# A change to a kernel

A Trainium2 kernel in Tile for eight cores. Each change is traced through the code before it is run; then its result is given, and at the end why.

## The inputs

From the reference program:

~~~python
kernel_name = 'mk_decoder_preln_d1_seqx_r8_b842ea'
~~~

The reference program's inputs, by name, type and shape, before any split over the cores:

~~~text
x: bfloat16 [8, 128, 512]
ctx_4096: bfloat16 [8, 128, 512]
mask_BxSxS2_ff0: bfloat16 [8, 128, 128]
L0_attn_w1: bfloat16 [512, 512]
L0_attn_w2: bfloat16 [512, 512]
L0_attn_b2: bfloat16 [512]
L0_attn_sparse_mask: bfloat16 [512, 512]
L0_xattn_wq: bfloat16 [512, 4096]
L0_xattn_wk: bfloat16 [512, 1024]
L0_xattn_wv: bfloat16 [512, 1024]
L0_xattn_wo: bfloat16 [4096, 512]
L0_ffn_w1q: bfloat16 [1376, 128]
L0_ffn_a1: bfloat16 [2, 512]
L0_ffn_b1: bfloat16 [1376, 2]
L0_ffn_w3q: bfloat16 [1376, 128]
L0_ffn_a3: bfloat16 [2, 512]
L0_ffn_b3: bfloat16 [1376, 2]
L0_ffn_w2q: bfloat16 [512, 344]
L0_ffn_a2: bfloat16 [2, 1376]
L0_ffn_b2: bfloat16 [512, 2]
~~~

## The kernel

This version passes the check below.

~~~python
import numpy as np
import ml_dtypes
from concourse import mybir
from concourse.libnrt import PhysicalAddress
from concourse.replica_groups import get_dma_mask_from_physical, logical_to_physical_core_id
BF = mybir.dt.bfloat16
F32 = mybir.dt.float32
ACT = mybir.ActivationFunctionType
OP = mybir.AluOpType
AX = mybir.AxisListType
ET = mybir.EngineType
EPS = 1e-5
def input_shard_spec():
    ax = ("core_a", "core_b", "hbm")
    return {
        "x": (ax, None, None),
        "ctx_4096": (ax, None, None),
        "mask_BxSxS2_ff0": (ax, None, None),
        "L0_attn_w1": (None, "hbm"),
        "L0_attn_w2": (("core_a", "core_b"), None),
        "L0_attn_sparse_mask": ("hbm", ("core_a", "core_b")),
    }
def _tables():
    d, seq = 128, 128
    inv = 1.0 / 10000.0 ** (np.arange(0, d, 2, dtype=np.float64) / d)
    ang = np.arange(seq, dtype=np.float64)[:, None] * inv[None, :]
    cos = np.concatenate([np.cos(ang), np.cos(ang)], -1).T
    sin = np.concatenate([np.sin(ang), np.sin(ang)], -1).T
    sgn = np.where(np.arange(d) < 64, 1.0, -1.0)[:, None]
    s = 1.0 / np.sqrt(128.0)
    tabs = [cos, sin, cos * s, -sgn * sin * s, sgn * cos * s, sin * s]
    return np.concatenate(tabs, 1).astype(np.float32).astype(ml_dtypes.bfloat16)
def kernel(tc, ins, outs):
    nc = tc.nc
    out = outs[0]
    ropec = nc.inline_tensor(_tables(), name="rope_consts")
    identc = nc.inline_tensor(np.eye(128, dtype=np.float32).astype(ml_dtypes.bfloat16), name="ident_const")
    sync = mybir.DependencyInfo(mybir.DependencyClass.Sync, mybir.DependencyReason.DATA)
    with (
        tc.sbuf_pool(name="w", bufs=1) as wp,
        tc.sbuf_pool(name="grp", bufs=3) as gp,
        tc.sbuf_pool(name="kk", bufs=2) as kp,
        tc.psum_pool(name="psq", bufs=2) as psq,
        tc.psum_pool(name="pss", bufs=2) as pss,
        tc.psum_pool(name="pst", bufs=2) as pst,
        tc.psum_pool(name="pso", bufs=1) as pso,
        tc.psum_pool(name="psacc", bufs=1) as psacc,
        tc.manual_schedule(engines={ET.PE, ET.Activation, ET.DVE, ET.Pool, ET.SP}),
    ):
        def mm(o, l, r, start, stop):
            nc.tensor.matmul(o, lhsT=l, rhs=r, start=start, stop=stop)
        def T(shape, name, dt=BF):
            return wp.tile(shape, dt, name=name)
        identt = T([128, 128], "identt")
        ident = identt[:]
        cst = T([128, 6, 128], "cst")
        w1 = T([128, 4, 256], "w1")
        w2 = T([128, 512], "w2")
        msk = T([128, 2, 128], "msk")
        x = T([128, 512], "x")
        ctx = T([128, 512], "ctx")
        b2a = T([1, 512], "b2a")
        am = T([128, 128], "am")
        wk = [T([128, 4, 512], f"wk{i}") for i in range(2)]
        wv = [T([128, 4, 512], f"wv{i}") for i in range(2)]
        wq = [T([128, 4, 512], f"wq{g}") for g in range(8)]
        wo = [T([128, 4, 512], f"wo{g}") for g in range(8)]
        w1n = T([86, 4, 512], "w1n")
        w3n = T([86, 4, 512], "w3n")
        w2n = T([128, 4, 344], "w2n")
        a13 = T([128, 512], "a13")
        a2n = T([64, 4, 384], "a2n")
        b1f = T([1, 2752], "b1f")
        b3f = T([1, 2752], "b3f")
        b2f = T([1, 1024], "b2f")
        wqr = ins["L0_xattn_wq"].rearrange("(c p) n -> p c n", p=128)
        wor = ins["L0_xattn_wo"].rearrange("(h p) n -> p h n", p=128)
        wkr = ins["L0_xattn_wk"].rearrange("(c p) n -> p c n", p=128)
        ld = nc.sync.dma_start
        ld(out=w2[:], in_=ins["L0_attn_w2"][:, :])
        ld(out=ident, in_=identc[:, :])
        ld(out=w1[:], in_=ins["L0_attn_w1"].rearrange("(c p) s -> p c s", p=128))
        ld(out=msk[:], in_=ins["L0_attn_sparse_mask"].rearrange("(c p) t -> p c t", p=128))
        ld(out=x[:], in_=ins["x"].rearrange("o s d -> (o s) d"))
        ld(out=ctx[:], in_=ins["ctx_4096"].rearrange("o s d -> (o s) d"))
        ld(out=b2a[:], in_=ins["L0_attn_b2"].rearrange("(o d) -> o d", o=1))
        ld(out=wk[0][:], in_=wkr[:, :, :512])
        zero = T([128, 512], "zero")
        nc.vector.memset(zero[:], 0.0)
        ones = T([1, 128], "ones")
        nc.vector.memset(ones[:], 1.0)
        epst = T([128, 1], "epst", F32)
        nc.vector.memset(epst[:], EPS)
        every = T([128, 8, 256], "every")
        mine = T([128, 256], "mine")
        full = T([128, 2, 8, 256], "full")
        nc.gpsimd.memset(full[:], 0.0)
        w1T = T([128, 4, 384], "w1T")
        w3T = T([128, 4, 384], "w3T")
        w2qT = T([128, 3, 512], "w2qT")
        bT = T([128, 4, 384], "bT")
        bT3 = T([128, 4, 384], "bT3")
        b2T = T([64, 512], "b2T")
        nc.gpsimd.memset(a13[:], 0.0)
        nc.gpsimd.memset(a2n[:], 0.0)
        nc.gpsimd.memset(w1T[:, :, 344:], 0.0)
        nc.gpsimd.memset(w3T[:, :, 344:], 0.0)
        nc.gpsimd.memset(w2qT[:, 2, :], 0.0)
        nc.gpsimd.memset(b2T[:], 0.0)
        nc.gpsimd.memset(bT[:], 0.0)
        def warm(n, cols=512):
            pw = pso.tile([128, 512], F32, name="po")
            for _ in range(n):
                mm(pw[:, :cols], zero[:, :128], zero[:, :cols], True, True)
        nc.scalar.preload_act_table_set('natural_log_exp_and_others')
        warm(5)
        def ln_scale(mv, tag):
            lv = T([128, 1], f"lv{tag}", F32)
            rs = T([128, 1], f"rs{tag}", F32)
            nc.scalar.activation(lv[:], mv[:, 1:2], ACT.Ln, bias=epst[:])
            nc.scalar.activation(rs[:], lv[:], ACT.Exp, scale=-0.5)
            return rs
        def ln_apply(dst, src, mv, rs):
            nc.vector.tensor_scalar(dst, src, mv[:, 0:1], rs[:], op0=OP.subtract, op1=OP.mult)
        def transpose4(src):
            p = pst.tile([128, 4, 128], BF, name="pt")
            for c in range(4):
                nc.tensor.transpose(p[:, c, :], src[:, c * 128:(c + 1) * 128], ident)
            return p
        def bc(i, n=4):
            return cst[:, i:i + 1, :].to_broadcast([128, n, 128])
        pt = transpose4(w2)
        w2T = T([128, 4, 128], "w2T")
        nc.vector.tensor_copy(w2T[:], pt[:])
        warm(2, 256)
        sta = T([128, 6], "sta", F32)
        mva = T([128, 2], "mva", F32)
        nc.vector.bn_stats(sta[:], x[:])
        pa = pss.tile([128, 512], F32, name="ps")
        for i in range(2):
            for c in range(4):
                mm(pa[:, i * 128:(i + 1) * 128], w1[:, c, i * 128:(i + 1) * 128], w2T[:, c, :], c == 0, c == 3)
        mine_i = nc.vector.tensor_mul(mine[:], pa[:, :256], msk[:].rearrange("p c t -> p (c t)"))
        def ldw(out, in_):
            i = nc.sync.dma_start(out=out, in_=in_)
            tc.add_manual_dep(i.ins, mine_i.ins.name, sync, reason="bulk loads queue behind the exchange")
        def ldq(g):
            ldw(wq[g][:], wqr[:, :, g * 512:(g + 1) * 512])
        def ldo(g):
            ldw(wo[g][:], wor[:, g * 4:(g + 1) * 4, :])
        with tc.collective(replica_groups=[list(range(8))], shared_outs=[every[:]], sems=1) as cc:
            (recv,) = cc.sems
            inc = cc.remote_dma_broadcast_einops(every[:], mine[:], remote_sem=recv, repeat="R p f -> S p R f")
            cc.wait_inc(recv, inc, acquire=[every[:]])
        wvr = ins["L0_xattn_wv"].rearrange("(c p) n -> p c n", p=128)
        ldw(cst[:], ropec[:, :].rearrange("p (a b) -> p a b", a=6))
        ldw(wk[1][:], wkr[:, :, 512:])
        ldq(0)
        ldw(wv[0][:], wvr[:, :, :512])
        ldq(1)
        ldw(am[:], ins["mask_BxSxS2_ff0"].rearrange("o s d -> (o s) d"))
        ldq(2)
        ldw(wv[1][:], wvr[:, :, 512:])
        ldw(w1n[:], ins["L0_ffn_w1q"].rearrange("(c q k) d -> q c (k d)", c=4, k=4))
        ldq(3)
        ldo(0)
        ldq(4)
        ldw(w3n[:], ins["L0_ffn_w3q"].rearrange("(c q k) d -> q c (k d)", c=4, k=4))
        ldo(1)
        ldq(5)
        for i, nm in enumerate(("L0_ffn_a1", "L0_ffn_a3")):
            ldw(a13[64 * i:64 * i + 64:32, :], ins[nm][:, :])
        ldw(a2n[0:64:32, :, :344], ins["L0_ffn_a2"].rearrange("r (c q) -> r c q", c=4))
        ldw(b1f[:], ins["L0_ffn_b1"].rearrange("(o h) r -> o (h r)", o=1))
        ldw(b3f[:], ins["L0_ffn_b3"].rearrange("(o h) r -> o (h r)", o=1))
        ldw(b2f[:], ins["L0_ffn_b2"].rearrange("(o h) r -> o (h r)", o=1))
        ldo(2)
        ldq(6)
        ldw(w2n[:], ins["L0_ffn_w2q"].rearrange("(c p) j -> p c j", p=128))
        ldo(3)
        ldq(7)
        for g in range(4, 8):
            ldo(g)
        kr = T([128, 8, 128], "kr")
        kr2 = T([128, 8, 128], "kr2")
        def kproj(t):
            pk = psq.tile([128, 4, 128], F32, name="pq")
            for j in range(4):
                for c in range(4):
                    mm(pk[:, j, :], wk[t][:, c, j * 128:(j + 1) * 128], ctxT[:, c, :], c == 0, c == 3)
            return pk
        def krope(t, ks, kw, which):
            dst, a, b = ((kr, 2, 3), (kr2, 5, 4))[which]
            m1 = kp.tile([128, 4, 128], BF, name="m1")
            m2 = kp.tile([128, 4, 128], BF, name="m2")
            return (
                lambda e: e.tensor_mul(m1[:], ks[:], bc(a)),
                lambda e: e.tensor_mul(m2[:], kw[:], bc(b)),
                lambda e: e.tensor_add(dst[:, 4 * t:4 * t + 4, :], m1[:], m2[:]),
            )
        nc.vector.bn_aggr(mva[:], sta[:])
        rsa = ln_scale(mva, "a")
        pc = transpose4(ctx)
        ctxT = T([128, 4, 128], "ctxT")
        nc.scalar.copy(ctxT[:], pc[:])
        nc.scalar.preload_act_table_set('gelu_and_others')
        xn = T([128, 512], "xn")
        ln_apply(xn[:], x[:], mva, rsa)
        px = transpose4(xn)
        xnT = T([128, 4, 128], "xnT")
        nc.vector.tensor_copy(xnT[:], px[:])
        pk0 = kproj(0)
        ks0 = kp.tile([128, 4, 128], BF, name="ks")
        kw0 = kp.tile([128, 4, 128], BF, name="kw")
        nc.scalar.copy(ks0[:], pk0[:])
        k0a = krope(0, ks0, kw0, 0)
        k0b = krope(0, ks0, kw0, 1)
        ev = every[:].rearrange("p (q h) (i t) -> p h i q t", h=2, i=2)
        ge = T([128, 512], "ge", F32)
        x1 = T([128, 512], "x1", F32)
        py = []
        for s in range(2):
            p = pss.tile([128, 2, 128], F32, name="ps")
            py.append(p)
            mm(p[:].rearrange("p q t -> p (q t)"), ones[:], b2a[:, s * 256:s * 256 + 256], True, False)
        for s in range(2):
            p = py[s]
            for h in range(2):
                for i in range(2):
                    mm(p[:], xnT[:, 2 * h + i, :], ev[:, h, i, 2 * s:2 * s + 2], False, h == 1 and i == 1)
            nc.scalar.activation(ge[:, s * 256:s * 256 + 256], p[:].rearrange("p q t -> p (q t)"), ACT.Gelu)
        nc.scalar.preload_act_table_set('natural_log_exp_and_others')
        k0b[0](nc.gpsimd)
        stb = T([128, 2, 6], "stb", F32)
        mvb = T([128, 2], "mvb", F32)
        k0a[0](nc.vector)
        for s in range(2):
            sl = slice(s * 256, s * 256 + 256)
            nc.vector.tensor_add(x1[:, sl], ge[:, sl], x[:, sl])
            nc.vector.bn_stats(stb[:, s, :], x1[:, sl])
        nc.vector.bn_aggr(mvb[:], stb[:].rearrange("p a b -> p (a b)"))
        rsb = ln_scale(mvb, "b")
        nc.scalar.copy(kw0[0:64], pk0[64:128])
        nc.scalar.copy(kw0[64:128], pk0[0:64])
        xn1 = T([128, 512], "xn1")
        warm(3)
        pk1 = kproj(1)
        xT = T([128, 4, 128], "xT")
        px1 = pst.tile([128, 4, 128], BF, name="pt")
        for s in range(2):
            sl = slice(s * 256, s * 256 + 256)
            ln_apply(xn1[:, sl], x1[:, sl], mvb, rsb)
        warm(2)
        for c in range(4):
            nc.tensor.transpose(px1[:, c, :], xn1[:, c * 128:(c + 1) * 128], ident)
        nc.vector.tensor_copy(xT[:], px1[:])
        k0a[1](nc.vector)
        k0a[2](nc.vector)
        for f in k0b[1:]:
            f(nc.gpsimd)
        ks1 = kp.tile([128, 4, 128], BF, name="ks")
        kw1 = kp.tile([128, 4, 128], BF, name="kw")
        nc.scalar.copy(ks1[:], pk1[:])
        nc.scalar.copy(kw1[0:64], pk1[64:128])
        nc.scalar.copy(kw1[64:128], pk1[0:64])
        k1 = [*krope(1, ks1, kw1, 0), *krope(1, ks1, kw1, 1)]
        S = {}
        v = T([128, 1024], "v")
        pacc = psacc.tile([128, 512], F32, name="pacc")
        def A(g):
            pq = psq.tile([128, 4, 128], F32, name="pq")
            for j in range(4):
                for c in range(4):
                    mm(pq[:, j, :], wq[g][:, c, j * 128:(j + 1) * 128], xT[:, c, :], c == 0, c == 3)
            q = gp.tile([128, 4, 128], BF, name="q")
            nc.scalar.copy(q[:], pq[:])
            S[g, "q"] = q
            S[g, "t"] = [gp.tile([128, 4, 128], BF, name=f"t{i + 1}") for i in range(2)]
        def R(g, i):
            nc.vector.tensor_mul(S[g, "t"][i][:], S[g, "q"][:], bc(i))
        def B(g):
            t1, t2 = S[g, "t"]
            ps = pss.tile([128, 4, 128], F32, name="ps")
            mm(ps[:], ident, am[:].rearrange("p (o k) -> p o k", o=1).to_broadcast([128, 4, 128]), True, False)
            for j in range(4):
                mm(ps[:, j, :], t1[:, j, :], kr[:, g, :], False, False)
                mm(ps[:, j, :], t2[:, j, :], kr2[:, g, :], False, j == 3)
            S[g, "s"] = ps
        def X(g):
            nm = gp.tile([128, 4], F32, name="nm")
            nc.vector.tensor_reduce(nm[:], S[g, "s"][:], axis=AX.X, op=OP.max, negate=True)
            S[g, "nm"] = nm
        def E(g):
            ps, nm = S[g, "s"], S[g, "nm"]
            p = gp.tile([128, 4, 128], BF, name="p")
            rs = gp.tile([128, 4], F32, name="rs")
            for j in range(4):
                nc.scalar.activation(p[:, j, :], ps[:, j, :], ACT.Exp, bias=nm[:, j:j + 1], accum_out=rs[:, j:j + 1])
            S[g, "p"] = p, rs
        def N(g, halves=1, eng=None):
            p, rs = S[g, "p"]
            rr = gp.tile([128, 4], F32, name="rr")
            pn = gp.tile([128, 4, 128], BF, name="pn")
            n = 4 // halves
            for h in range(halves):
                js = slice(h * n, h * n + n)
                nc.vector.reciprocal(rr[:, js], rs[:, js])
                (eng or nc.gpsimd).tensor_mul(
                    pn[:, js, :], p[:, js, :],
                    rr[:, js].rearrange("p (j o) -> p j o", o=1).to_broadcast([128, n, 128]))
            S[g, "pn"] = pn
        def C(g):
            pn = S[g, "pn"]
            pp = pst.tile([128, 4, 128], BF, name="pt")
            for j in range(4):
                nc.tensor.transpose(pp[:, j, :], pn[:, j, :], ident)
            S[g, "pp"] = pp
        def P(g):
            pT = gp.tile([128, 4, 128], BF, name="pT")
            nc.vector.tensor_copy(pT[:], S[g, "pp"][:])
            S[g, "pT"] = pT
        def D(g):
            po = pso.tile([128, 4, 128], F32, name="po")
            mm(po[:], v[:, g * 128:(g + 1) * 128], S[g, "pT"][:], True, True)
            oT = gp.tile([128, 4, 128], BF, name="oT")
            nc.scalar.copy(oT[:], po[:])
            S[g, "oT"] = oT
        def O(g):
            for j in range(4):
                mm(pacc[:], S[g, "oT"][:, j, :], wo[g][:, j, :], g == 0 and j == 0, g == 6 and j == 3)
        def vproj(t):
            pv = psq.tile([128, 512], F32, name="pq")
            for c in range(4):
                mm(pv[:], ctxT[:, c, :], wv[t][:, c, :], c == 0, c == 3)
            nc.vector.tensor_copy(v[:, t * 512:(t + 1) * 512], pv[:])
        def w13(src, dst, h):
            p = pst.tile([128, 2, 4, 86], BF, name="pt")
            for c in range(2):
                for k in range(4):
                    nc.tensor.transpose(p[:, c, k, :], src[:, 2 * h + c, k * 128:(k + 1) * 128], identt[:86, :86])
            nc.vector.tensor_copy(dst[:, 2 * h:2 * h + 2, :344].rearrange("p c (q k) -> p c k q", k=4), p[:])
        def w2t(js):
            p = pst.tile([128, len(js), 4, 128], BF, name="pt")
            n = 128 if js[0] < 2 else 88
            for i, j in enumerate(js):
                for c in range(4):
                    nc.tensor.transpose(p[:n, i, c, :], w2n[:, c, j * 128:j * 128 + n], ident)
            nc.vector.tensor_copy(w2qT[:n, js[0]:js[-1] + 1, :], p[:n].rearrange("p j c o -> p j (c o)"))
        aT = T([128, 4, 128], "aT")
        a2T = T([128, 12, 64], "a2T")
        def at():
            p = transpose4(a13)
            nc.vector.tensor_copy(aT[:], p[:])
        def a2t():
            p = pst.tile([128, 12, 64], BF, name="pt")
            for i in range(12):
                ci, j = divmod(i, 3)
                nc.tensor.transpose(p[:, i, :], a2n[:, ci, j * 128:(j + 1) * 128], identt[:64, :64])
            nc.vector.tensor_copy(a2T[:], p[:])
        def lora_b(k):
            src, dst, base = ((b1f, bT, 0), (b3f, bT3, 64))[k]
            for r in range(2):
                nc.gpsimd.tensor_copy(dst[base + 32 * r:base + 32 * r + 1, :, :344], src[:].rearrange("o (c q r) -> o r c q", r=2, c=4)[:, r])
        prep = {2: lambda: w13(w1n, w1T, 0), 3: lambda: w13(w1n, w1T, 1), 4: lambda: w13(w3n, w3T, 0),
                5: lambda: w13(w3n, w3T, 1), 6: lambda: w2t([0, 1]), 7: a2t}
        A(0)
        R(0, 0)
        R(0, 1)
        vproj(0)
        k1[0](nc.gpsimd)
        for g in range(8):
            if g >= 2:
                P(g - 2)
            if g >= 1:
                N(g - 1)
            if g + 1 < 8:
                A(g + 1)
            if g >= 2:
                D(g - 2)
            if g + 1 < 8:
                R(g + 1, 0)
            B(g)
            X(g)
            E(g)
            if g + 1 < 8:
                R(g + 1, 1)
            if g in prep:
                prep[g]()
            if g == 1:
                vproj(1)
            if g >= 3:
                O(g - 3)
            if g >= 1:
                C(g - 1)
            if g < 3:
                for f in k1[2 * g + 1:2 * g + 3]:
                    f(nc.gpsimd)
            if g == 3:
                nc.gpsimd.memset(bT3[:], 0.0)
            if g in (4, 5):
                lora_b(g - 4)
            if g == 6:
                for r in range(2):
                    nc.gpsimd.tensor_copy(b2T[32 * r:32 * r + 1, :], b2f[:].rearrange("o (q r) -> o r q", r=2)[:, r])
        P(6)
        at()
        O(5)
        D(6)
        w2t([2])
        p, rs = S[7, "p"]
        rr = gp.tile([128, 4], F32, name="rr")
        pn = gp.tile([128, 4, 128], BF, name="pn")
        pT = gp.tile([128, 4, 128], BF, name="pT")
        oT = gp.tile([128, 4, 128], BF, name="oT")
        hs = [slice(0, 2), slice(2, 4)]
        for js in hs:
            nc.vector.reciprocal(rr[:, js], rs[:, js])
            nc.vector.tensor_mul(pn[:, js, :], p[:, js, :], rr[:, js].rearrange("p (j o) -> p j o", o=1).to_broadcast([128, 2, 128]))
        pps = []
        for js in hs:
            pp = pst.tile([128, 2, 128], BF, name="pt")
            for j in range(2):
                nc.tensor.transpose(pp[:, j, :], pn[:, js.start + j, :], ident)
            pps.append(pp)
        for js, pp in zip(hs, pps):
            nc.vector.tensor_copy(pT[:, js, :], pp[:])
        O(6)
        for js, cp in zip(hs, (nc.scalar.copy, nc.vector.tensor_copy)):
            po = psq.tile([128, 2, 128], F32, name="pq")
            mm(po[:], v[:, 7 * 128:], pT[:, js, :], True, True)
            cp(oT[:, js, :], po[:])
        S[7, "oT"] = oT
        x2a = T([128, 512], "x2a", F32)
        nc.vector.tensor_add(x2a[:], pacc[:], x1[:])
        x2 = T([128, 512], "x2", F32)
        stc = T([128, 2, 6], "stc", F32)
        mvc = T([128, 2], "mvc", F32)
        for s in range(2):
            sl = slice(s * 256, s * 256 + 256)
            p7 = pss.tile([128, 256], F32, name="ps")
            for j in range(4):
                mm(p7[:], S[7, "oT"][:, j, :], wo[7][:, j, sl], j == 0, j == 3)
            nc.vector.tensor_add(x2[:, sl], p7[:], x2a[:, sl])
            nc.vector.bn_stats(stc[:, s, :], x2[:, sl])
        nc.vector.bn_aggr(mvc[:], stc[:].rearrange("p a b -> p (a b)"))
        rsc = ln_scale(mvc, "c")
        nc.scalar.preload_act_table_set('silu_and_others')
        warm(7)
        xc = xn
        nc.vector.tensor_scalar(xc[:], x2[:], mvc[:, 0:1], None, op0=OP.subtract)
        rsD = T([128, 128], "rsD")
        nc.vector.tensor_scalar(rsD[:], ident, rsc[:], None, op0=OP.mult)
        pf = psq.tile([128, 128], F32, name="pq")
        for c in range(4):
            mm(pf[:], xc[:, c * 128:(c + 1) * 128], rsD[:], c == 0, c == 3)
        yf = T([128, 128], "yf")
        nc.vector.tensor_copy(yf[:], pf[:])
        p = psq.tile([128, 4, 128], F32, name="pq")
        for c in range(4):
            mm(p[:, c, :], xc[:, c * 128:(c + 1) * 128], rsD[:], c == 0, c == 3)
        yT = T([128, 4, 128], "yT")
        nc.scalar.copy(yT[:], p[:])
        gT = T([128, 4, 3, 128], "gT")
        G = {}
        def base(c):
            pg = psq.tile([128, 3, 128], F32, name="pq")
            pup = pss.tile([128, 3, 128], F32, name="ps")
            G[c] = pg, pup
            for dst, wt in ((pg, w1T), (pup, w3T)):
                for j in range(3):
                    mm(dst[:, j, :], wt[:, c, j * 128:(j + 1) * 128], yf[:], j == 0, False)
        def lora(c):
            pg, pup = G[c]
            for dst, bt in ((pg, bT), (pup, bT3)):
                for j in range(3):
                    mm(dst[:, j, :], bt[:, c, j * 128:(j + 1) * 128], u[:], False, j == 2)
            sg = kp.tile([128, 3, 128], BF, name="sg")
            nc.scalar.activation(sg[:], pg[:], ACT.Silu)
            nc.vector.tensor_mul(gT[:, c], sg[:], pup[:])
        base(0)
        base(1)
        pu = pso.tile([128, 128], F32, name="po")
        for c in range(4):
            mm(pu[:], aT[:, c, :], yT[:, c, :], c == 0, c == 3)
        u = T([128, 128], "u")
        nc.vector.tensor_scalar(u[:], pu[:], 0.5, None, op0=OP.mult)
        lora(0)
        lora(1)
        g1 = T([128, 3, 128], "g1")
        gf = T([128, 3, 128], "gf")
        nc.vector.tensor_add(g1[:], gT[:, 0], gT[:, 1])
        pvv = pso.tile([64, 128], F32, name="po")
        def lora2(c):
            for j in range(3):
                mm(pvv[:], a2T[:, c * 3 + j, :], gT[:, c, j, :], c == 0 and j == 0, c == 3 and j == 2)
        base(2)
        lora(2)
        nc.vector.tensor_add(gf[:], g1[:], gT[:, 2])
        base(3)
        lora(3)
        lora2(0)
        lora2(1)
        lora2(2)
        pz = [psacc.tile([128, 512], F32, name="pacc"), pst.tile([128, 256], F32, name="pt")]
        for s in range(2):
            for j in range(3):
                mm(pz[s][:, :256], gf[:, j, :], w2qT[:, j, s * 256:s * 256 + 256], j == 0, False)
        lora2(3)
        vv = T([64, 128], "vv")
        nc.scalar.mul(vv[:], pvv[:], 0.5)
        z = T([128, 512], "z")
        for s in range(2):
            sl = slice(s * 256, s * 256 + 256)
            for j in range(3):
                mm(pz[s][:, :256], gT[:, 3, j, :], w2qT[:, j, sl], False, False)
            mm(pz[s][:, :256], vv[:], b2T[:, sl], False, True)
            nc.vector.tensor_add(z[:, sl], pz[s][:, :256], x2[:, sl])
        with tc.collective(replica_groups=[list(range(8))], shared_outs=[full[:]], sems=2) as cc:
            for arm in tc.SwitchCoreId([ET.Pool], n=128):
                rank = arm.logical % 8
                dst = logical_to_physical_core_id(arm.logical - rank)
                mask = get_dma_mask_from_physical(arm.pa.phys, dst)
                to = PhysicalAddress.from_phys(dst)
                if rank == 0:
                    cc.wait_entry_barrier(synchronizes=[full[:]])
                for s in range(2):
                    if rank:
                        cc.remote_dma(full[:, s, rank], z[:, s * 256:s * 256 + 256], remote_sem=cc.sems[s],
                                      pid=to.pnc, routing_id=to.rid, dma_engine_mask=mask)
                    else:
                        cc.wait_inc(cc.sems[s], sum(
                            bin(get_dma_mask_from_physical(logical_to_physical_core_id(arm.logical + r), dst)).count("1")
                            for r in range(1, 8)), acquire=[full[:, s]])
        for s in range(2):
            sl = slice(s * 256, s * 256 + 256)
            nc.sync.dma_start(out=out[1:, :, sl].rearrange("b s d -> s b d"), in_=full[:, s, 1:])
        nc.scalar.dma_start(out=out[0], in_=z[:])
~~~

## The check

Each version is built for the chip and then run in the instruction-level simulator with its race detector on. The run must end, and the outputs must be finite and agree with the reference within bounds. A version can fail by a data race, a semaphore race, a deadlock, NaN or inf, wrong values, a read of memory that it has not written, or a refusal by the build. The simulator fills memory that was never written with NaN and refuses most reads of bytes that still belong to an earlier tile. Tile gives a tile its slot at its first write; tiles of one tag take their slots in the order in which the code first writes them, while other ready work may be reordered; a deadlock over slots is found when the kernel is built.

## Change 1, to the kernel above

~~~diff
--- before.py
+++ after.py
@@ -10,6 +10,7 @@
 AX = mybir.AxisListType
 ET = mybir.EngineType
 EPS = 1e-5
+NEG = -3.0e38
 def input_shard_spec():
     ax = ("core_a", "core_b", "hbm")
     return {
@@ -19,6 +20,9 @@
         "L0_attn_w1": (None, "hbm"),
         "L0_attn_w2": (("core_a", "core_b"), None),
         "L0_attn_sparse_mask": ("hbm", ("core_a", "core_b")),
+        "L0_ffn_w1q": (ax, None),
+        "L0_ffn_w3q": (ax, None),
+        "L0_ffn_w2q": (ax, None),
     }
 def _tables():
     d, seq = 128, 128
@@ -65,9 +69,8 @@
         wv = [T([128, 4, 512], f"wv{i}") for i in range(2)]
         wq = [T([128, 4, 512], f"wq{g}") for g in range(8)]
         wo = [T([128, 4, 512], f"wo{g}") for g in range(8)]
-        w1n = T([86, 4, 512], "w1n")
-        w3n = T([86, 4, 512], "w3n")
-        w2n = T([128, 4, 344], "w2n")
+        f13 = T([86, 4, 128], "f13")
+        f2 = T([64, 344], "f2")
         a13 = T([128, 512], "a13")
         a2n = T([64, 4, 384], "a2n")
         b1f = T([1, 2752], "b1f")
@@ -94,18 +97,14 @@
         every = T([128, 8, 256], "every")
         mine = T([128, 256], "mine")
         full = T([128, 2, 8, 256], "full")
-        nc.gpsimd.memset(full[:], 0.0)
-        w1T = T([128, 4, 384], "w1T")
-        w3T = T([128, 4, 384], "w3T")
-        w2qT = T([128, 3, 512], "w2qT")
+        fmine = T([128, 536], "fmine")
+        fall = T([128, 8, 536], "fall")
         bT = T([128, 4, 384], "bT")
         bT3 = T([128, 4, 384], "bT3")
         b2T = T([64, 512], "b2T")
         nc.gpsimd.memset(a13[:], 0.0)
         nc.gpsimd.memset(a2n[:], 0.0)
-        nc.gpsimd.memset(w1T[:, :, 344:], 0.0)
-        nc.gpsimd.memset(w3T[:, :, 344:], 0.0)
-        nc.gpsimd.memset(w2qT[:, 2, :], 0.0)
+        nc.gpsimd.memset(fmine[:], 0.0)
         nc.gpsimd.memset(b2T[:], 0.0)
         nc.gpsimd.memset(bT[:], 0.0)
         def warm(n, cols=512):
@@ -154,29 +153,32 @@
             cc.wait_inc(recv, inc, acquire=[every[:]])
         wvr = ins["L0_xattn_wv"].rearrange("(c p) n -> p c n", p=128)
         ldw(cst[:], ropec[:, :].rearrange("p (a b) -> p a b", a=6))
+        for i, nm in enumerate(("L0_ffn_w1q", "L0_ffn_w3q")):
+            ldw(f13[:, 2 * i:2 * i + 2, :], ins[nm].rearrange("(a p) d -> p a d", a=2))
+        ldw(f2[:], ins["L0_ffn_w2q"][:, :])
         ldw(wk[1][:], wkr[:, :, 512:])
         ldq(0)
         ldw(wv[0][:], wvr[:, :, :512])
+        ldw(am[:], ins["mask_BxSxS2_ff0"].rearrange("o s d -> (o s) d"))
         ldq(1)
-        ldw(am[:], ins["mask_BxSxS2_ff0"].rearrange("o s d -> (o s) d"))
         ldq(2)
         ldw(wv[1][:], wvr[:, :, 512:])
-        ldw(w1n[:], ins["L0_ffn_w1q"].rearrange("(c q k) d -> q c (k d)", c=4, k=4))
         ldq(3)
         ldo(0)
         ldq(4)
-        ldw(w3n[:], ins["L0_ffn_w3q"].rearrange("(c q k) d -> q c (k d)", c=4, k=4))
         ldo(1)
         ldq(5)
         for i, nm in enumerate(("L0_ffn_a1", "L0_ffn_a3")):
             ldw(a13[64 * i:64 * i + 64:32, :], ins[nm][:, :])
-        ldw(a2n[0:64:32, :, :344], ins["L0_ffn_a2"].rearrange("r (c q) -> r c q", c=4))
+        a2r = ins["L0_ffn_a2"].rearrange("r (c s i) -> r c s i", c=4, s=2)
+        for s in range(2):
+            ldw(a2n[0:64:32, :, s * 128:s * 128 + 128], a2r[:, :, s, :128])
+            ldw(a2n[0:64:32, :, 256 + s * 44:300 + s * 44], a2r[:, :, s, 128:])
         ldw(b1f[:], ins["L0_ffn_b1"].rearrange("(o h) r -> o (h r)", o=1))
         ldw(b3f[:], ins["L0_ffn_b3"].rearrange("(o h) r -> o (h r)", o=1))
         ldw(b2f[:], ins["L0_ffn_b2"].rearrange("(o h) r -> o (h r)", o=1))
         ldo(2)
         ldq(6)
-        ldw(w2n[:], ins["L0_ffn_w2q"].rearrange("(c p) j -> p c j", p=128))
         ldo(3)
         ldq(7)
         for g in range(4, 8):
@@ -206,6 +208,11 @@
         nc.scalar.preload_act_table_set('gelu_and_others')
         xn = T([128, 512], "xn")
         ln_apply(xn[:], x[:], mva, rsa)
+        py = []
+        for s in range(2):
+            p = pss.tile([128, 2, 128], F32, name="ps")
+            py.append(p)
+            mm(p[:].rearrange("p q t -> p (q t)"), ones[:], b2a[:, s * 256:s * 256 + 256], True, False)
         px = transpose4(xn)
         xnT = T([128, 4, 128], "xnT")
         nc.vector.tensor_copy(xnT[:], px[:])
@@ -218,11 +225,6 @@
         ev = every[:].rearrange("p (q h) (i t) -> p h i q t", h=2, i=2)
         ge = T([128, 512], "ge", F32)
         x1 = T([128, 512], "x1", F32)
-        py = []
-        for s in range(2):
-            p = pss.tile([128, 2, 128], F32, name="ps")
-            py.append(p)
-            mm(p[:].rearrange("p q t -> p (q t)"), ones[:], b2a[:, s * 256:s * 256 + 256], True, False)
         for s in range(2):
             p = py[s]
             for h in range(2):
@@ -243,21 +245,35 @@
         nc.scalar.copy(kw0[0:64], pk0[64:128])
         nc.scalar.copy(kw0[64:128], pk0[0:64])
         xn1 = T([128, 512], "xn1")
-        warm(3)
+        warm(1)
+        pF = pso.tile([128, 536], BF, name="po")
+        for i in range(4):
+            nc.tensor.transpose(pF[:, i * 86:i * 86 + 86], f13[:, i, :], identt[:86, :86])
+        f2v = f2[:].rearrange("p (s i) -> p s i", s=2)
+        nc.tensor.transpose(pF[:, 344:408], f2v[:, 0, :128], identt[:64, :64])
+        nc.tensor.transpose(pF[:, 408:472], f2v[:, 1, :128], identt[:64, :64])
+        f2t = T([64, 2, 44], "f2t")
+        nc.gpsimd.tensor_copy(f2t[:], f2v[:, :, 128:])
+        nc.tensor.transpose(pF[:88, 472:536], f2t[:].rearrange("p s i -> p (s i)"), identt[:64, :64])
         pk1 = kproj(1)
         xT = T([128, 4, 128], "xT")
         px1 = pst.tile([128, 4, 128], BF, name="pt")
         for s in range(2):
             sl = slice(s * 256, s * 256 + 256)
             ln_apply(xn1[:, sl], x1[:, sl], mvb, rsb)
-        warm(2)
         for c in range(4):
             nc.tensor.transpose(px1[:, c, :], xn1[:, c * 128:(c + 1) * 128], ident)
         nc.vector.tensor_copy(xT[:], px1[:])
         k0a[1](nc.vector)
         k0a[2](nc.vector)
+        nc.vector.tensor_copy(fmine[:, :472], pF[:, :472])
+        nc.vector.tensor_copy(fmine[:88, 472:], pF[:88, 472:])
         for f in k0b[1:]:
             f(nc.gpsimd)
+        with tc.collective(replica_groups=[list(range(8))], shared_outs=[fall[:]], sems=1) as cc:
+            (recv,) = cc.sems
+            inc = cc.remote_dma_broadcast_einops(fall[:], fmine[:], remote_sem=recv, repeat="R p f -> S p R f")
+            cc.wait_inc(recv, inc, acquire=[fall[:]])
         ks1 = kp.tile([128, 4, 128], BF, name="ks")
         kw1 = kp.tile([128, 4, 128], BF, name="kw")
         nc.scalar.copy(ks1[:], pk1[:])
@@ -281,15 +297,19 @@
         def B(g):
             t1, t2 = S[g, "t"]
             ps = pss.tile([128, 4, 128], F32, name="ps")
-            mm(ps[:], ident, am[:].rearrange("p (o k) -> p o k", o=1).to_broadcast([128, 4, 128]), True, False)
-            for j in range(4):
-                mm(ps[:, j, :], t1[:, j, :], kr[:, g, :], False, False)
+            for j in range(4):
+                mm(ps[:, j, :], t1[:, j, :], kr[:, g, :], j == 0, False)
                 mm(ps[:, j, :], t2[:, j, :], kr2[:, g, :], False, j == 3)
             S[g, "s"] = ps
         def X(g):
+            mx = gp.tile([128, 4], F32, name="mx")
             nm = gp.tile([128, 4], F32, name="nm")
-            nc.vector.tensor_reduce(nm[:], S[g, "s"][:], axis=AX.X, op=OP.max, negate=True)
+            sm = gp.tile([128, 4, 128], F32, name="sm")
+            for j in range(4):
+                nc.vector.tensor_tensor_reduce(sm[:, j, :], S[g, "s"][:, j, :], am[:], 1.0, NEG, OP.add, OP.max, mx[:, j:j + 1])
+            nc.vector.tensor_scalar(nm[:], mx[:], -1.0, None, op0=OP.mult)
             S[g, "nm"] = nm
+            S[g, "s"] = sm
         def E(g):
             ps, nm = S[g, "s"], S[g, "nm"]
             p = gp.tile([128, 4, 128], BF, name="p")
@@ -327,25 +347,12 @@
             S[g, "oT"] = oT
         def O(g):
             for j in range(4):
-                mm(pacc[:], S[g, "oT"][:, j, :], wo[g][:, j, :], g == 0 and j == 0, g == 6 and j == 3)
+                mm(pacc[:], S[g, "oT"][:, j, :], wo[g][:, j, :], False, g == 7 and j == 3)
         def vproj(t):
             pv = psq.tile([128, 512], F32, name="pq")
             for c in range(4):
                 mm(pv[:], ctxT[:, c, :], wv[t][:, c, :], c == 0, c == 3)
             nc.vector.tensor_copy(v[:, t * 512:(t + 1) * 512], pv[:])
-        def w13(src, dst, h):
-            p = pst.tile([128, 2, 4, 86], BF, name="pt")
-            for c in range(2):
-                for k in range(4):
-                    nc.tensor.transpose(p[:, c, k, :], src[:, 2 * h + c, k * 128:(k + 1) * 128], identt[:86, :86])
-            nc.vector.tensor_copy(dst[:, 2 * h:2 * h + 2, :344].rearrange("p c (q k) -> p c k q", k=4), p[:])
-        def w2t(js):
-            p = pst.tile([128, len(js), 4, 128], BF, name="pt")
-            n = 128 if js[0] < 2 else 88
-            for i, j in enumerate(js):
-                for c in range(4):
-                    nc.tensor.transpose(p[:n, i, c, :], w2n[:, c, j * 128:j * 128 + n], ident)
-            nc.vector.tensor_copy(w2qT[:n, js[0]:js[-1] + 1, :], p[:n].rearrange("p j c o -> p j (c o)"))
         aT = T([128, 4, 128], "aT")
         a2T = T([128, 12, 64], "a2T")
         def at():
@@ -359,10 +366,14 @@
             nc.vector.tensor_copy(a2T[:], p[:])
         def lora_b(k):
             src, dst, base = ((b1f, bT, 0), (b3f, bT3, 64))[k]
+            v5 = src[:].rearrange("o (c s i r) -> o r c s i", r=2, c=4, s=2)
             for r in range(2):
-                nc.gpsimd.tensor_copy(dst[base + 32 * r:base + 32 * r + 1, :, :344], src[:].rearrange("o (c q r) -> o r c q", r=2, c=4)[:, r])
-        prep = {2: lambda: w13(w1n, w1T, 0), 3: lambda: w13(w1n, w1T, 1), 4: lambda: w13(w3n, w3T, 0),
-                5: lambda: w13(w3n, w3T, 1), 6: lambda: w2t([0, 1]), 7: a2t}
+                row = dst[base + 32 * r:base + 32 * r + 1]
+                nc.gpsimd.tensor_copy(row[:, :, :256].rearrange("o c (s i) -> o c s i", s=2), v5[:, r, :, :, :128])
+                nc.gpsimd.tensor_copy(row[:, :, 256:344].rearrange("o c (s i) -> o c s i", s=2), v5[:, r, :, :, 128:])
+        frest = T([128, 2, 4, 88], "frest")
+        x1h = T([128, 512], "x1h")
+        x1l = T([128, 512], "x1l")
         A(0)
         R(0, 0)
         R(0, 1)
@@ -384,10 +395,20 @@
             E(g)
             if g + 1 < 8:
                 R(g + 1, 1)
-            if g in prep:
-                prep[g]()
             if g == 1:
                 vproj(1)
+                nc.vector.tensor_copy(x1h[:], x1[:])
+                nc.vector.tensor_sub(x1l[:], x1[:], x1h[:])
+            if g == 2:
+                mm(pacc[:], ident, x1h[:], True, False)
+                mm(pacc[:], ident, x1l[:], False, False)
+            if g == 6:
+                at()
+                for w in range(2):
+                    nc.gpsimd.tensor_copy(frest[:, w].rearrange("p c (s i) -> p c s i", s=2),
+                                          fall[:, :, 172 * w + 128:172 * w + 172].rearrange("p (c s) i -> p c s i", s=2))
+            if g == 7:
+                a2t()
             if g >= 3:
                 O(g - 3)
             if g >= 1:
@@ -403,10 +424,7 @@
                 for r in range(2):
                     nc.gpsimd.tensor_copy(b2T[32 * r:32 * r + 1, :], b2f[:].rearrange("o (q r) -> o r q", r=2)[:, r])
         P(6)
-        at()
         O(5)
-        D(6)
-        w2t([2])
         p, rs = S[7, "p"]
         rr = gp.tile([128, 4], F32, name="rr")
         pn = gp.tile([128, 4, 128], BF, name="pn")
@@ -416,6 +434,7 @@
         for js in hs:
             nc.vector.reciprocal(rr[:, js], rs[:, js])
             nc.vector.tensor_mul(pn[:, js, :], p[:, js, :], rr[:, js].rearrange("p (j o) -> p j o", o=1).to_broadcast([128, 2, 128]))
+        D(6)
         pps = []
         for js in hs:
             pp = pst.tile([128, 2, 128], BF, name="pt")
@@ -430,24 +449,17 @@
             mm(po[:], v[:, 7 * 128:], pT[:, js, :], True, True)
             cp(oT[:, js, :], po[:])
         S[7, "oT"] = oT
-        x2a = T([128, 512], "x2a", F32)
-        nc.vector.tensor_add(x2a[:], pacc[:], x1[:])
+        O(7)
         x2 = T([128, 512], "x2", F32)
-        stc = T([128, 2, 6], "stc", F32)
+        stc = T([128, 6], "stc", F32)
         mvc = T([128, 2], "mvc", F32)
-        for s in range(2):
-            sl = slice(s * 256, s * 256 + 256)
-            p7 = pss.tile([128, 256], F32, name="ps")
-            for j in range(4):
-                mm(p7[:], S[7, "oT"][:, j, :], wo[7][:, j, sl], j == 0, j == 3)
-            nc.vector.tensor_add(x2[:, sl], p7[:], x2a[:, sl])
-            nc.vector.bn_stats(stc[:, s, :], x2[:, sl])
-        nc.vector.bn_aggr(mvc[:], stc[:].rearrange("p a b -> p (a b)"))
+        nc.vector.bn_stats(stc[:], pacc[:])
+        nc.vector.bn_aggr(mvc[:], stc[:])
         rsc = ln_scale(mvc, "c")
         nc.scalar.preload_act_table_set('silu_and_others')
         warm(7)
         xc = xn
-        nc.vector.tensor_scalar(xc[:], x2[:], mvc[:, 0:1], None, op0=OP.subtract)
+        nc.vector.tensor_scalar(xc[:], pacc[:], mvc[:, 0:1], None, op0=OP.subtract)
         rsD = T([128, 128], "rsD")
         nc.vector.tensor_scalar(rsD[:], ident, rsc[:], None, op0=OP.mult)
         pf = psq.tile([128, 128], F32, name="pq")
@@ -455,20 +467,22 @@
             mm(pf[:], xc[:, c * 128:(c + 1) * 128], rsD[:], c == 0, c == 3)
         yf = T([128, 128], "yf")
         nc.vector.tensor_copy(yf[:], pf[:])
-        p = psq.tile([128, 4, 128], F32, name="pq")
+        p = pso.tile([128, 4, 128], F32, name="po")
         for c in range(4):
             mm(p[:, c, :], xc[:, c * 128:(c + 1) * 128], rsD[:], c == 0, c == 3)
         yT = T([128, 4, 128], "yT")
         nc.scalar.copy(yT[:], p[:])
+        nc.scalar.copy(x2[:], pacc[:])
         gT = T([128, 4, 3, 128], "gT")
         G = {}
         def base(c):
             pg = psq.tile([128, 3, 128], F32, name="pq")
             pup = pss.tile([128, 3, 128], F32, name="ps")
             G[c] = pg, pup
-            for dst, wt in ((pg, w1T), (pup, w3T)):
-                for j in range(3):
-                    mm(dst[:, j, :], wt[:, c, j * 128:(j + 1) * 128], yf[:], j == 0, False)
+            for dst, o in ((pg, 0), (pup, 172)):
+                mm(dst[:, 0, :], fall[:, 2 * c, o:o + 128], yf[:], True, False)
+                mm(dst[:, 1, :], fall[:, 2 * c + 1, o:o + 128], yf[:], False, False)
+                mm(dst[:88, 2, :], frest[:, o // 172, c, :], yf[:], False, False)
         def lora(c):
             pg, pup = G[c]
             for dst, bt in ((pg, bT), (pup, bT3)):
@@ -479,7 +493,7 @@
             nc.vector.tensor_mul(gT[:, c], sg[:], pup[:])
         base(0)
         base(1)
-        pu = pso.tile([128, 128], F32, name="po")
+        pu = pst.tile([128, 128], F32, name="pt")
         for c in range(4):
             mm(pu[:], aT[:, c, :], yT[:, c, :], c == 0, c == 3)
         u = T([128, 128], "u")
@@ -498,21 +512,19 @@
         nc.vector.tensor_add(gf[:], g1[:], gT[:, 2])
         base(3)
         lora(3)
-        lora2(0)
-        lora2(1)
-        lora2(2)
+        nc.vector.tensor_add(gf[:], gf[:], gT[:, 3])
+        for c in range(4):
+            lora2(c)
         pz = [psacc.tile([128, 512], F32, name="pacc"), pst.tile([128, 256], F32, name="pt")]
-        for s in range(2):
-            for j in range(3):
-                mm(pz[s][:, :256], gf[:, j, :], w2qT[:, j, s * 256:s * 256 + 256], j == 0, False)
-        lora2(3)
         vv = T([64, 128], "vv")
         nc.scalar.mul(vv[:], pvv[:], 0.5)
         z = T([128, 512], "z")
         for s in range(2):
             sl = slice(s * 256, s * 256 + 256)
+            o = pz[s][:, :256].rearrange("p (r d) -> p r d", r=4)
             for j in range(3):
-                mm(pz[s][:, :256], gT[:, 3, j, :], w2qT[:, j, sl], False, False)
+                n = 128 if j < 2 else 88
+                mm(o, gf[:n, j, :], fall[:n, 4 * s:4 * s + 4, 344 + 64 * j:408 + 64 * j], j == 0, False)
             mm(pz[s][:, :256], vv[:], b2T[:, sl], False, True)
             nc.vector.tensor_add(z[:, sl], pz[s][:, :256], x2[:, sl])
         with tc.collective(replica_groups=[list(range(8))], shared_outs=[full[:]], sems=2) as cc:
~~~

### Trace

1. Hunks in order.
   - `NEG` is added, and three FFN weights become sharded eight ways.
   - `w1n/w3n/w2n` become `f13` and `f2`.
   - The memset of `full` goes, as do `w1T/w3T/w2qT` and their memsets. `fmine` (memset) and `fall` arrive.
   - New loads of `f13`, `f2` and the split `a2n`; `am` moves one place.
   - `py` (tag `ps`) moves ahead of `px`.
   - `pF` (tag `po`), `f2t`, the `fmine` copies and a second broadcast are added.
   - `B` drops the mask matmul; `X` adds the mask through `sm`.
   - `O` always uses start False; `x1h`/`x1l` seed `pacc`. `lora_b` is reindexed and `frest` added.
   - In the tail, `O(7)` replaces `p7`, `x2` is copied from `pacc`, `p` moves to `po`, `pu` to `pt`, and `base` and `pz` read `fall`.

2. Do the shards have the right shapes? The old `(c q k) d` with c=4, q=86, k=4 gives 1376 rows, so a core holds 172 = 2*86. `f13[:, 2*i:2*i+2, :]` is [86,2,128] and matches. `w2q` has 512 rows, so 64 per core, and `f2` is [64,344].

3. Are the transposes into `pF` legal? Each row is 536*2 = 1072 bytes, inside one 2 KiB bank. Starts 0, 86, 172, 258, 344, 408, 472 are all even, and the counts 86 and 64 are even. The Trainium skill's PSUM page says a 2-byte transpose writes aligned pairs correctly with unit step, even runs and 4-byte starts. Its bit clearing harms nothing, since none of these accumulate. The last transpose writes only 88 partitions, and `fmine[:88, 472:]` reads only those. Rows 88..127 of `fmine` come from its memset.

4. Does the permuted hidden order agree everywhere?
   - For c=0, j=0 uses core 0 rows 0..127, j=1 uses core 1 rows 172..299, and j=2 takes 44 from each through `frest`. For c=3 the cores are 6 and 7.
   - `a2n` puts s=0 at 0..127 and 256..299, s=1 at 128..255 and 300..343.
   - `lora_b` uses the same (s i) split.
   - `w2` uses `f2v[:, 0, :128]`, `f2v[:, 1, :128]`, then `f2t`.
   - All four agree. The output block 4*s..4*s+3 by 64 gives columns 256*s onward.

5. Does `dst[:88, 2, :]` leave rows 88..127 wrong? `base` starts the bank at j=0 over all quadrants. The 88-row write may set bits through row 95, so `lora` may add zero onto old finite contents in rows 88..95, and rows 96..127 are overwritten. The old contents are projections or scores. `gf[:n, j, :]` excludes these rows, and the `a2T` rows from 344 on are zero through `memset(a2n[:])`, so `lora2` multiplies finite values by zero. This closes while the values stay finite.

6. Does `pacc` start properly? At g=2 `mm(pacc[:], ident, x1h[:], True, False)` opens it, then `x1l`. `O(0)` runs at g=3, `O(5)` and `O(6)` in the tail, and `O(7)` stops the group. `x1h` and `x1l` are written at g=1 on DVE. The PE runs matmuls in program order. `pz[0]` takes the single `pacc` slot only after `bn_stats`, the subtraction and the `x2` copy.

7. Is `X` legal? `tensor_tensor_reduce` has one PSUM input and one SBUF input, which the PSUM page permits. `mx` columns 0..3 are each written before `nm` reads them, and `sm` is written before `E`. The seed -3.0e38 is finite.

8. Can slots cycle?
   - `po`: warm, `pF`, D(0)..D(6), warm(7), `p`, `pvv`; each has a reader that does not depend on its successor.
   - `ps`: `pa`, `py0`, `py1`; `pa` is freed by `mine_i`.
   - `pt` at g=6: P(4) has consumed pp(4) before `at()`, and C(5) follows. At g=7, P(5) precedes `a2t()`.
   - `pq` at the tail: `pf`, then base(0), base(1); `pf` is freed by the `yf` copy.
   - No cycle appears.

9. Does Pool stall? Its order is `k0b[0]`, the `f2t` copy, `k0b[1:]`, then the collective. `f2t` needs only the `f2` load. The transpose of `f2t` precedes `kproj(1)`, which Pool does not need at that point.

10. Space: removed are 4096*2 + 2752 + 3072*3 + 2048 = 22208 bytes. Added are 1024 + 688 + 1072 + 8576 + 176 + 1408 + 2048, plus 6144 for `sm` and under 100 for `mx`, about 21.2 KB. The total does not grow.

11. Who writes `fall`? The broadcast fills all eight R blocks, and `wait_inc` with `acquire=[fall[:]]` precedes the `frest` copy at g=6 and `base`. The library's semaphore handling is not printed; the form is that of `every`.

12. Who writes `full` now? The removed line was `nc.gpsimd.memset(full[:], 0.0)`. The remaining writers are the arms with `if rank:`, whose target is `to`, the physical core of rank 0. On rank 0 blocks 1..7 arrive and are waited for with `acquire=[full[:, s]]`. Block 0 stays unwritten but is not read.

13. What do ranks 1..7 read? The closing `nc.sync.dma_start(out=out[1:, :, sl]..., in_=full[:, s, 1:])` lies outside the switch, so every core issues it. On core 1 no instruction writes its own `full`, and nobody sends to it. The former zeros were supplied only by the memset. The simulator fills such bytes with NaN, and the closing copy reads them on seven cores on every schedule. Whether those cores' outputs are inspected is not printed. The earlier zeros there cannot have equalled a full reference, so values may be compared on rank 0 alone, yet finiteness may still be tested on each core.

14. Weighing: mapping, banks, slots and accumulation all close. The single certain defect is the copy of never-written `full` on the non-root cores. If only rank 0's output were examined and DMA reads were untested, the version would pass. The forecast is a failure by NaN, with a reported unwritten read as the near alternative.

Verdict before the run: it produces NaN or inf (chance of passing: 39 in 100).

### Result

The version read memory that it had not written, or went out of bounds.

~~~text
concourse.bass_interp.WorkerFailure: Worker process crashed during simulation: 1 (exit code 1), 2 (exit code 1), 5 (exit code 1), 7 (exit code 1)
Worker 1 raised RuntimeError: Attempt to read data for psum tensor pq_1015 (id: 56) accessed memory that's potentially conflicting with
- pq_813 (line 287, id: 39)
(The other workers' errors are in this exception's `raised`, and on stderr.)
~~~

## Trying a fix

Worker 1 reports a read through `pq_1015` (id 56) of bytes of `pq_813` (id 39, line 287). Line 287 is `pq = psq.tile(...)` in `A`, so `pq_1015` is likely a `pg` of `base`. The new `mm(dst[:88, 2, :], ...)` leaves rows 88..127 of columns 256..383 unwritten. The two tail `po` tiles and `pf` reach at most column 255, so those bytes still belong to an `A` tile when `lora` accumulates over all 128 rows. Finite contents, step 5's excuse, do not license that read. `base` must write all rows; zero columns in `frest` do so for `pg` and `pup`. A kindred unwritten read is that of `full` on ranks 1..7 (step 13), so its removed memset returns.

~~~diff
--- before.py
+++ after.py
@@ -98,4 +98,5 @@
         mine = T([128, 256], "mine")
         full = T([128, 2, 8, 256], "full")
+        nc.gpsimd.memset(full[:], 0.0)
         fmine = T([128, 536], "fmine")
         fall = T([128, 8, 536], "fall")
@@ -372,5 +373,6 @@
                 nc.gpsimd.tensor_copy(row[:, :, :256].rearrange("o c (s i) -> o c s i", s=2), v5[:, r, :, :, :128])
                 nc.gpsimd.tensor_copy(row[:, :, 256:344].rearrange("o c (s i) -> o c s i", s=2), v5[:, r, :, :, 128:])
-        frest = T([128, 2, 4, 88], "frest")
+        frest = T([128, 2, 4, 128], "frest")
+        nc.gpsimd.memset(frest[:, :, :, 88:], 0.0)
         x1h = T([128, 512], "x1h")
         x1l = T([128, 512], "x1l")
@@ -406,5 +408,5 @@
                 at()
                 for w in range(2):
-                    nc.gpsimd.tensor_copy(frest[:, w].rearrange("p c (s i) -> p c s i", s=2),
+                    nc.gpsimd.tensor_copy(frest[:, w, :, :88].rearrange("p c (s i) -> p c s i", s=2),
                                           fall[:, :, 172 * w + 128:172 * w + 172].rearrange("p (c s) i -> p c s i", s=2))
             if g == 7:
@@ -483,5 +485,5 @@
                 mm(dst[:, 0, :], fall[:, 2 * c, o:o + 128], yf[:], True, False)
                 mm(dst[:, 1, :], fall[:, 2 * c + 1, o:o + 128], yf[:], False, False)
-                mm(dst[:88, 2, :], frest[:, o // 172, c, :], yf[:], False, False)
+                mm(dst[:, 2, :], frest[:, o // 172, c, :], yf[:], False, False)
         def lora(c):
             pg, pup = G[c]
~~~

The third matmul of `base` now writes 128 rows with cleared bits, so `lora` adds only onto its own tile, and the padded rows become exact zeros because `bT` and `bT3` are zero there. `frest` grows by 640 bytes per partition, inside the margin of step 10. The memset of `full` stands where the passing version had it. The remaining risk is a fault in the second exchange or the reordered tail that the crash hid. Chance of passing: 83 in 100.

The patched version passed the check.

The run confirms that full-width `frest` with zero tails, written to `dst[:, 2, :]`, clears the refusal; on a chip the patched version was not run. It cures the fault and gives up 640 bytes per partition. "`base` must write all rows" is too strong: it is one cure, the one tried here. Nor did `lora` accumulate over all 128 rows there: in rows 96..127 the bits are clear, so it overwrites, and only rows 88..95 take the old bytes. The restored memset of `full` was not tested alone, so its need is not proven.

## Why change 1 failed

The rule that decides is the check's refusal of bytes of an earlier tile, together with the Trainium skill's PSUM page: bits are per 32-partition quadrant and column, so the 88-row write sets them through row 95 and a start-False matmul adds there. Before the change, the zero-padded `w1T` and `w3T`, written at full width, protected these lines.

On a chip (not run) these rows would not change the output: they are finite, `gf[:n, j, :]` drops them, and `a2T` is zero there.

The trace in hindsight. The forecast missed: it blamed `full`, but the run stopped earlier, on PSUM. Step 5 decided it. It found that `lora` "may add zero onto old finite contents in rows 88..95", then wrote "This closes while the values stay finite". False: the check refuses the read itself, whatever the values. Step 14's "accumulation all close" and "The single certain defect" fall with it, and so does its claim that with only rank 0 examined "the version would pass". Step 8 also gives every `po` tile a reader, but nothing reads the tiles of `warm`; no fault came of that. Steps 12 and 13 read the code rightly: no printed line writes `full` on ranks 1..7 before the closing copy. Whether that would have failed was not run, since the patched version restores the memset. The byte counts in steps 3 and 10 recount correctly.

To carry over. When a change narrows the output rows of one matmul in a PSUM accumulation group, check that wherever a later start-False matmul finds a bit set, this tile has been written. The rows to look at include those from the narrow write's end to the end of its last 32-partition quadrant, whose bits it sets without writing them. Discarding the rows later does not excuse the read.
